# Transformer block chain: self and cross attention, GEGLU, second attention, feed-forward

A Trainium2 kernel in raw Bass, and a series of changes to it. Each change is traced through the code, then its result is given.

The kernel runs five phases, `SELF`, `CROSS`, `GEGLU`, `CROSS2` and `FFN`, over 2048 rows cut into eight groups of 256. TensorE, ScalarE, VectorE, GpSimd and the sync queue each walk the same groups, and a group also prepares work for one, two or three groups ahead. PSUM holds three rotating `stage` banks, the four banks of `scp` and `out0p`; `stage_for` lets TensorE refill a `stage` bank once the copy of the use three places earlier has been counted. `Counts` replays the intended order in Python and gives the semaphore value that each wait names, so an engine must increment in exactly that order. Operands of the large matmuls are split into a high part and a rest, and `three` sums three products.

## The inputs

The reference program's inputs, by name, type and shape:

~~~text
x: float32 [32, 64, 128]
ctx_768: float32 [32, 64, 96]
L0_xattn_Wq1: float32 [128, 1024]
L0_xattn_Wk1: float32 [128, 1024]
L0_xattn_Wv1: float32 [128, 1024]
L0_xattn_Wo1: float32 [1024, 128]
L0_xattn_bo1: float32 [128]
L0_xattn_Wq2: float32 [128, 1024]
L0_xattn_Wk2: float32 [96, 1024]
L0_xattn_Wv2: float32 [96, 1024]
L0_xattn_Wo2: float32 [1024, 128]
L0_xattn_bo2: float32 [128]
L0_xattn_Wp: float32 [128, 1024]
L0_xattn_bp: float32 [1024]
L0_xattn_Wf: float32 [512, 128]
L0_xattn_bf: float32 [128]
L0_xattn_g1: float32 [128]
L0_xattn_b1: float32 [128]
L0_xattn_g2: float32 [128]
L0_xattn_b2: float32 [128]
L0_xattn_g3: float32 [128]
L0_xattn_b3: float32 [128]
L1_xattn_Wq: float32 [128, 128]
L1_xattn_bq: float32 [128]
L1_xattn_Wk: float32 [96, 128]
L1_xattn_bk: float32 [128]
L1_xattn_Wv: float32 [96, 128]
L1_xattn_bv: float32 [128]
L1_xattn_Wo: float32 [128, 128]
L1_xattn_bo: float32 [128]
L1_xattn_ln_g: float32 [128]
L1_xattn_ln_b: float32 [128]
L1_xattn_W1: float32 [128, 512]
L1_xattn_b1: float32 [512]
L1_xattn_W2: float32 [512, 128]
L1_xattn_b2: float32 [128]
~~~

## The kernel

This version passes the check below. Parts that the changes do not touch are left out, as marked.

~~~python
import concourse.bass as bass
from concourse import mybir
from contextlib import ExitStack
F32 = mybir.dt.float32
F32R = mybir.dt.float32r
ACT = mybir.ActivationFunctionType
ALU = mybir.AluOpType
AX = mybir.AxisListType
B, N, D, C = 32, 64, 128, 96
H, DH = 16, 64
H1 = D // H
FF = 4 * D
EPS = 1e-5
ROWS = 128
TILES = B * N // ROWS
T = 2
GB = T * ROWS // N
GR = T * ROWS
GROUPS = TILES // T
PAIRS = H // 2
BANK = 512
SELF, CROSS, GEGLU, CROSS2, FFN = range(5)
PHASES = 5
WARM_UP = 8
WITH_CTX = (CROSS, CROSS2)
PROJ_BY_DVE = (5, 7)
def copiers(kind, i):
    if kind == "proj":
        return (0, 1) if i in PROJ_BY_DVE else (1, 0)
    if kind == "val":
        return 1, 1
    if kind == "av":
        return (1, 0) if i % 2 == 0 else (0, 1)
    if kind in ("x", "qk", "at", "up1", "pt"):
        return 1, 0
    return 0, 1
class Step:
# ... lines 38 to 45 left out
    def before(self):
        if self.first > 0:
            return Step(self.phase, self.first - 1, self.turn, self.turns)
        return Step(SELF, GROUPS - 1) if self.phase == CROSS else None
    def is_group(self, phase, first):
        return self.turn is None and self.phase == phase and self.first == first
    def at(self, scale, offset=0):
        if self.turn is None:
            return self.first * scale + offset
        return self.turn * (2 * scale) + (self.first * scale + offset)
class Counts:
# ... lines 57 to 65 left out
    def tick(self, name, key, n=1):
        self.total[name] = self.total.get(name, 0) + n
        self.value[(name, *key)] = self.total[name]
    def use(self, kind, p, g, i=0, staged=True):
        self.tick("full", (kind, p, g, i))
        for name, n in zip(("act", "dve"), copiers("up1" if kind == "up" and p == FFN else kind, i)):
            self.tick(name, (kind, p, g, i), n)
        if staged:
            self.uses.append((kind, p, g, i))
    def x(self, p, g):
        if p != CROSS2:
            for name in ("stats", "mean", "rstd", "biased"):
                self.tick(name, (p, g))
            if p in (SELF, CROSS) or (p == GEGLU and g < 2):
                self.tick("centred", (p, g))
            if p == FFN:
                self.tick("summed2", (p, g))
        self.tick("normed", (p, g))
        if p != CROSS2:
            self.tick("high", (p, g))
            self.tick("rest", (p, g))
        if p in WITH_CTX:
            self.tick(f"ctx{g % 2}", (p, g), 16)
            self.tick("ctx_turned", (p, g))
        self.use("x", p, g)
# ... lines 91 to 100 left out
    def qk(self, p, g):
        self.use("qk", p, g)
        self.tick("masked", (p, g))
    def group(self, p, g):
# ... lines 105 to 122 left out
            for i in (2, 3):
                self.use("av", p, g, i)
            self.tick("out0", (p, g))
            self.tick("added", (p, g))
        elif p == CROSS2:
            last = one.phase != CROSS2
            if g > 0:
                for i in (2, 3):
                    self.use("pt", p, g - 1, i)
            if not last:
                self.qk(p, g + 1)
                self.use("v", p, g + 1)
                self.x(two.phase, two.first)
            self.tick("scores", (p, g))
            for t in range(T):
                self.softmax(p, g, t)
            for i in (0, 1):
                self.use("pt", p, g, i)
            if g > 0:
                self.use("at", p, g - 1)
                self.use("wo", p, g - 1)
            for name in ("out0", "norm", "atted"):
                self.tick(name, (p, g))
            if last:
                for i in (2, 3):
                    self.use("pt", p, g, i)
                self.p(one.phase, one.first, (0, 1))
                self.x(two.phase, two.first)
                self.use("at", p, g)
                self.p(one.phase, one.first, (2, 3))
                self.use("wo", p, g)
        else:
            if one:
                self.p(one.phase, one.first, (0, 1))
# ... lines 157 to 161 left out
    def softmax(self, p, g, t):
        for name in ("max", "shifted", "exp"):
            self.tick(name, (p, g, t))
        if p != CROSS2:
            for name in ("scores", "sums", "recip", "probs"):
                self.tick(name, (p, g, t))
# ... lines 168 to 180 left out
    def at(self, name, step, *rest, kind=None):
        head = (name,) if kind is None else (name, kind)
        tail = rest if kind is None else (rest or (0,))
        return self.linear(lambda g: self.value[(*head, step.phase, g, *tail)], step)
    def start_of(self, name, step):
        return self.linear(lambda g: self.start[(name, step.phase, g)], step)
    def bank(self, kind, step, i=0):
        return self.uses.index((kind, step.phase, step.first, i)) % 3
def attention_blocks(nc, w, out):
    cnt = Counts()
    ctx = ExitStack()
    with ctx:
        def sb(name, shape, dt=F32):
            return ctx.enter_context(nc.sbuf_tensor(name, shape, dt))
        def ps(name, shape):
            return ctx.enter_context(nc.psum_tensor(name, shape, F32))
        def sem(name):
            return ctx.enter_context(nc.semaphore(name))
# ... lines 199 to 252 left out
        BIAS = 100
        FIRST_VECTORS = {G1: "L0_xattn_g1", B1_: "L0_xattn_b1", BIAS + BO1: "L0_xattn_bo1"}
        VECTORS = {G2: "L0_xattn_g2", B2_: "L0_xattn_b2", G3: "L0_xattn_g3", B3_: "L0_xattn_b3", G4: "L1_xattn_ln_g",
# ... lines 256 to 314 left out
        def each_group(eng, body, looks_far=False):
            for p in range(PHASES):
# ... lines 317 to 321 left out
                for g in range(lead):
                    body(Step(p, g))
                turns = (GROUPS - tail - lead) // 2
                with eng.Fori(0, turns) as turn:
                    body(Step(p, lead, turn, turns))
                    body(Step(p, lead + 1, turn, turns))
                for g in range(GROUPS - tail, GROUPS):
                    body(Step(p, g))
        def own_bank(kind, step):
            return kind == "down" or (kind == "up" and step.first >= 1) or \
                (kind == "x" and (step.first < 2 if step.phase == CROSS2 else step.first >= 2 and step.phase in (GEGLU, FFN)))
        def home(kind, step, i=0):
            if kind == "av" and i < 2:
                return scp[:, i, :]
            if not own_bank(kind, step):
                return stage[cnt.bank(kind, step, i)]
            if kind == "down":
                return scp[:, 2 + step.parity, :]
            if kind == "x":
                return scp[:, 1, :]
            end = (cnt.start[("uses", step.phase, 0)] - 1) % 3
            return (stage[(end + 1) % 3], stage[(end + 2) % 3], out0p, stage[end])[i]
        def far(s):
            starts = s.turn is None and s.first == GROUPS - 1 and s.phase in (CROSS, CROSS2)
            three = s.ahead(3) if starts or s.phase in (GEGLU, FFN) else None
            return three if three and three.phase in (GEGLU, FFN) else None
        def masked_keys(s):
            return masked_k[:, s.parity, :, :].rearrange("p (b h) n -> p b h n", b=GB)
        def quarters(t):
            return scp[:, :, t * 4 * N:(t + 1) * 4 * N].rearrange("p r (h n) -> p r h n", n=N)
# ... lines 352 to 373 left out
        def _(sp):
# ... lines 375 to 405 left out
            for p in WITH_CTX:
                for g in range(2):
                    if p == CROSS2:
                        sp.wait_ge(ctx_turned, cnt.at("ctx_turned", Step(CROSS, GROUPS - 2 + g)))
                    load_ctx(Step(p, g))
                with sp.Fori(0, GROUPS // 2 - 1) as turn:
                    for g in range(2):
                        sp.wait_ge(ctx_turned, cnt.at("ctx_turned", Step(p, g, turn, GROUPS // 2 - 1)))
                        load_ctx(Step(p, g + 2, turn, GROUPS // 2 - 1))
            o = out.rearrange("b n d -> (b n) d").rearrange("(t p) d -> p t d", p=ROWS)
            def store(step):
                sp.wait_ge(dve, cnt.at("dve", step, kind="down"))
                sp.dma_start(o[:, bass.ds(step.at(T), T), :],
                             row_slice(rows2, step, 0, T).rearrange("p (t d) -> p t d", d=D)).then_inc(stored, 16)
# ... lines 420 to 423 left out
            store(Step(FFN, GROUPS - 1))
            sp.wait_ge(stored, 16 * GROUPS)
        @block.tensor
        def _(pe):
            def stage_for(group, kind, step, i=0):
                n = cnt.uses.index((kind, step.phase, step.first, i))
                bank = home(kind, step, i)
                if own_bank(kind, step):
                    if kind == "up" and i == 3:
                        pe.wait_ge(dve, cnt.start_of("dve", group))
                    return bank
                if kind == "up" and i == 2 and step.is_group(GEGLU, 1):
                    pe.wait_ge(added, cnt.at("added", Step(CROSS, GROUPS - 1)))
                if group is not None and (group.phase in (GEGLU, FFN) or group.is_group(CROSS2, 0)):
                    into = n - cnt.start[("uses", group.phase, group.first)]
                    if into == 2 and cnt.uses[n - 3][0] != "down":
                        pe.wait_ge(dve, cnt.start_of("dve", group))
                    if into < 3:
                        return bank
                elif group is None and n < 3:
                    return bank
                kind, p, g, i = cnt.uses[n - 3]
                turn, turns = (group.turn, group.turns) if group is not None else (None, 1)
                a, v = copiers("up1" if kind == "up" and p == FFN else kind, i)
                if a:
                    pe.wait_ge(act, cnt.at("act", Step(p, g, turn, turns), i, kind=kind))
                if v:
                    pe.wait_ge(dve, cnt.at("dve", Step(p, g, turn, turns), i, kind=kind))
                return bank
            def three(dst, weights, moving, start=True):
                (wh, wr), (mh, mr) = weights, moving
                nc.tensor.matmul(dst, wh, mh, start=start, stop=False)
                nc.tensor.matmul(dst, wh, mr, start=False, stop=False)
                return nc.tensor.matmul(dst, wr, mh, start=False, stop=True)
            def x_step(s, group):
                bank = stage_for(group, "x", s)
                pe.wait_ge(normed, cnt.at("normed", s))
                if s.phase in WITH_CTX:
                    pe.wait_ge(ctx_loaded[s.parity], cnt.at(f"ctx{s.parity}", s))
                    for t in range(T):
                        last = nc.tensor.transpose(bank[0:C, GR + t * ROWS:GR + (t + 1) * ROWS],
                                                   ctx_in[s.parity][:, t, :], ident[:, :])
                    last.then_inc(ctx_turned, 1)
                for t in range(T):
                    last = nc.tensor.transpose(bank[:, t * ROWS:(t + 1) * ROWS], xn[:, t, :], ident[:, :])
                last.then_inc(full, 1)
            def proj_step(s, group, which=range(8)):
                if which[0] == 0:
                    pe.wait_ge(rest, cnt.at("rest", s))
                for i in which:
                    if s.is_group(SELF, 0) and i % 2 == 0:
                        pe.wait_ge(rest_self, 1 + i // 2)
                    if s.is_group(CROSS, 0) and i % 4 == 0:
                        pe.wait_ge(rest_cross, 1 + i // 4)
                    weights, moving, k = ((wq_s, src[s.parity], D), (wk_s, keys_of(s), kdim[s.phase]))[i // 4]
                    bank = stage_for(group, "proj", s, i)
                    for e in range(2):
                        a = 2 * (i % 4) + e
                        last = three(bank[:, e * GR:(e + 1) * GR],
                                     [m[0:k, a * 128:(a + 1) * 128] for m in weights[s.phase]],
                                     [m[0:k, :] for m in moving])
                    last.then_inc(full, 1)
            def p_step(s, group, which=range(4)):
                par = s.parity
                if s.phase == CROSS2:
                    qk_step(s, group)
                    v_step(s, group)
                    return
                if which[0] == 0:
                    pe.wait_ge(rest, cnt.at("rest", s))
                if s.turn is None and s.first == 0 and which[0] == 0:
                    pe.wait_ge(rest_w, 1 if s.phase == GEGLU else 2)
                for i in which:
                    bank = stage_for(group, "up", s, i)
                    if s.phase == GEGLU:
                        three(bank[:, 0:GR], [m[:, i * 128:(i + 1) * 128] for m in wp_s], [m[:, :] for m in src[par]])
                        last = three(bank[:, GR:2 * GR], [m[:, FF + i * 128:FF + (i + 1) * 128] for m in wp_s],
                                     [m[:, :] for m in src[par]])
                    else:
                        last = three(bank[:, 0:GR], [m[:, i * 128:(i + 1) * 128] for m in w1_s],
                                     [m[:, :] for m in src[par]])
                    last.then_inc(full, 1)
# ... lines 506 to 521 left out
            def scores_step(s, t):
                if t == 0:
                    pe.wait_ge(act, cnt.at("act", s, 7, kind="proj"))
                    pe.wait_ge(dve, cnt.at("dve", s, PROJ_BY_DVE[-1], kind="proj"))
                    if s.before():
                        pe.wait_ge(act, cnt.at("act", s.before(), 0, kind="av"))
                        pe.wait_ge(dve, cnt.at("dve", s.before(), 1, kind="av"))
                for a in range(PAIRS):
                    for e in range(2):
                        h = slice(64 * e, 64 * e + 64)
                        for b in range(2):
                            n = slice((2 * t + b) * N, (2 * t + b + 1) * N)
                            last = nc.tensor.matmul(scp[64 * b:64 * b + 64, 2 * t + e, a * N:(a + 1) * N],
                                                    heads_of[0][h, a, n], heads_of[1][h, a, n], start=True, stop=True)
                last.then_inc(scores, 1)
            def cross2_scores_step(s, before):
                if before is None:
                    pe.wait_ge(act, cnt.at("act", Step(CROSS2, 1), kind="x"))
                    pe.wait_ge(dve, cnt.at("dve", Step(GEGLU, GROUPS - 1), kind="down"))
                else:
                    pe.wait_ge(shifted, cnt.at("shifted", before, 1))
                pe.wait_ge(masked, cnt.at("masked", s))
                for t in range(T):
                    for b in range(2):
                        for r in range(4):
                            q = slice(32 * r, 32 * r + 32)
                            last = nc.tensor.matmul(scp[64 * b:64 * b + 64, r, t * 4 * N:(t + 1) * 4 * N],
                                                    qT[s.parity][q, (2 * t + b) * N:(2 * t + b + 1) * N],
                                                    masked_keys(s)[q, 2 * t + b, :, :], start=True, stop=True)
                last.then_inc(scores, 1)
            def val_step(s, which):
                k = kdim[s.phase]
                if s.is_group(SELF, 0):
                    pe.wait_ge(rest_self, 5)
                if s.is_group(CROSS, 0):
# ... lines 557 to 561 left out
                                 [m[0:k, :].rearrange("p (m i d) -> p m i d", i=2, d=2 * DH)[:, :, i, :]
                                  for m in wv_s[s.phase]])
                    last.then_inc(full, 1)
            def turn_step(s, t):
                pe.wait_ge(probs, cnt.at("probs", s, t))
                for c in range(2):
                    for q in range(4):
                        a = 4 * c + q
                        last = nc.tensor.transpose(scp[:, 2 * t + c, q * 128:(q + 1) * 128],
                                                   pr[t][:, a * 128:(a + 1) * 128], ident[:, :])
                    last.then_inc(turned, 1)
            def cross2_turn_step(s, t):
                pe.wait_ge(exped, cnt.at("exp", s, t))
                for c in range(2):
                    bank = stage_for(s, "pt", s, 2 * t + c)
                    for q in range(4):
                        a = 4 * c + q
                        last = nc.tensor.transpose(bank[:, q * 128:(q + 1) * 128],
                                                   pr[t][:, a * 128:(a + 1) * 128], ident[:, :])
                    last.then_inc(full, 1)
            def av_step(s, t):
                if t == 0:
                    banks = [home("av", s, i) for i in range(2)]
                else:
                    banks = [stage_for(s, "av", s, 2 + i) for i in range(2)]
                pe.wait_ge(act, cnt.at("act", s, 2 * t + 1, kind="val"))
                pe.wait_ge(dve, cnt.at("dve", s, 2 * t + 1, kind="val"))
                pe.wait_ge(pt_act, cnt.at("pt_act", s, t, 0))
                pe.wait_ge(pt_dve, cnt.at("pt_dve", s, t))
# ... lines 591 to 601 left out
            def out_step(s, t):
                before = s.before()
                if t == 0 and before:
                    pe.wait_ge(added, cnt.at("added", before))
                if t == 0 and s.turn is None and s.first == 0:
                    pe.wait_ge(loaded_w[s.phase]["o"], 16)
                pe.wait_ge(act, cnt.at("act", s, 2 * t, kind="av"))
                pe.wait_ge(dve, cnt.at("dve", s, 2 * t + 1, kind="av"))
                for a in range(PAIRS):
                    last = nc.tensor.matmul(out0p[:, t * D:(t + 1) * D], ot[:, a // 2, a % 2, t, :],
                                            wo_w[s.phase][:, a, :], start=(a == 0), stop=(a == PAIRS - 1))
                if t == 1:
                    last.then_inc(out0, 1)
            def cross2_out_step(s, t):
                if t == 0:
                    pe.wait_ge(dve, cnt.at("dve", s, kind="v"))
                v = 2 * (H1 + 1)
                for a in range(PAIRS):
                    if a % 4 == 0:
                        pe.wait_ge(act, cnt.at("act", s, 2 * t + a // 4, kind="pt"))
                    for b in range(2):
                        last = nc.tensor.matmul(out0p[64 * b:64 * b + 64, (t * PAIRS + a) * v:(t * PAIRS + a + 1) * v],
                                                pt[t][:, a, 64 * b:64 * b + 64],
                                                vb[s.parity][:, 2 * t + b, a, :], start=True, stop=True)
                if t == 1:
                    last.then_inc(out0, 1)
            def at_step(s, group):
                bank = stage_for(group, "at", s)
                pe.wait_ge(atted, cnt.at("atted", s))
                for t in range(T):
                    last = nc.tensor.transpose(bank[:, t * ROWS:(t + 1) * ROWS], att[:, t, :], ident[:, :])
                last.then_inc(full, 1)
            def wo_step(s, group):
                bank = stage_for(group, "wo", s)
                pe.wait_ge(act, cnt.at("act", s, kind="at"))
                for t in range(T):
                    last = nc.tensor.matmul(bank[:, t * D:(t + 1) * D], attT[:, t * ROWS:(t + 1) * ROWS],
                                            wo1[:, :], start=True, stop=True)
                last.then_inc(full, 1)
            def group(s):
                one, two = s.ahead(1), s.ahead(2)
                if s.phase in (GEGLU, FFN) or s.is_group(CROSS2, 0):
                    pe.wait_ge(act, cnt.start_of("act", s))
                    pe.wait_ge(dve, cnt.start_of("dve", s) - 1)
                if s.phase in (SELF, CROSS):
                    before, last = s.before(), one.phase == GEGLU
# ... lines 648 to 665 left out
                    if last:
                        p_step(one, s, (2, 3))
                    x_step(two, s)
                    av_step(s, 1)
                    if last:
                        out_step(s, 0)
                        out_step(s, 1)
                elif s.phase == CROSS2:
                    before, last = s.before(), one.phase != CROSS2
                    if before:
                        cross2_turn_step(before, 1)
                    if not last:
                        qk_step(one, s)
                    if before:
                        cross2_out_step(before, 1)
                    if not last:
                        v_step(one, s)
                        x_step(two, s)
                    cross2_turn_step(s, 0)
                    if before:
                        at_step(before, s)
                    cross2_out_step(s, 0)
                    if before:
                        wo_step(before, s)
                    if not last:
                        cross2_scores_step(one, s)
                    else:
                        cross2_turn_step(s, 1)
                        p_step(one, s, (0, 1))
                        cross2_out_step(s, 1)
                        x_step(two, s)
                        at_step(s, s)
                        p_step(one, s, (2, 3))
                        wo_step(s, s)
                else:
                    if one:
                        p_step(one, s, (0, 1))
                    if two:
                        x_step(two, s)
                    if one and one.phase == s.phase:
                        p_step(one, s, (2, 3))
                    bank = home("down", s)
                    wd = wf if s.phase == GEGLU else w2
                    for t in range(T):
                        for i in range(FF // 128):
                            last = nc.tensor.matmul(bank[:, t * D:(t + 1) * D],
                                                    hid[s.parity][:, i, t * ROWS:(t + 1) * ROWS], wd[:, i, :],
                                                    start=(i == 0), stop=(i == FF // 128 - 1))
                    last.then_inc(full, 1)
                    if one and one.phase == CROSS2:
                        cross2_scores_step(one, None)
            pe.wait_ge(made_ident, 2)
            for _ in range(WARM_UP):
                nc.tensor.matmul(out0p[:, 0:128], ident[:, :], ident[:, :], start=True, stop=True)
            x_step(Step(SELF, 0), None)
            proj_step(Step(SELF, 0), None, range(4))
            x_step(Step(SELF, 1), None)
            proj_step(Step(SELF, 0), None, range(4, 8))
            each_group(pe, group)
        @block.scalar
        def _(sc):
            def copy(dst, s):
                return nc.scalar.activation(dst, s, ACT.Copy)
            def x_step(s):
                sc.wait_ge(full, cnt.at("full", s, kind="x"))
                bank = home("x", s)
                if s.phase == CROSS2:
                    last = copy(xT[s.parity][:, :], bank[:, 0:GR])
                else:
                    g = {SELF: G1, CROSS: G2, GEGLU: G3, FFN: G4}[s.phase]
                    if s.is_group(CROSS, 0):
                        sc.wait_ge(loaded_small, 16 * len(VECTORS))
                    last = nc.scalar.activation(xT[s.parity][:, :], bank[:, 0:GR], ACT.Identity,
                                                scale=cols[:, g:g + 1], bias=cols[:, g + 1:g + 2])
                if s.phase in WITH_CTX:
                    last = copy(cT[s.parity][:, :], bank[0:C, GR:2 * GR])
                last.then_inc(act, 1)
                if s.phase == CROSS2:
                    return
                sc.wait_ge(act, cnt.at("act", s, kind="x"))
                last = copy(src[s.parity][0][:, :], xT[s.parity][:, :])
                if s.phase == CROSS:
                    last = copy(ctx_src[s.parity][0][:, :], cT[s.parity][:, :])
                last.then_inc(high, 1)
            def p_step(s, which=range(4)):
                par = s.parity
                if s.phase in (SELF, CROSS):
                    for i in which:
                        if i in PROJ_BY_DVE:
                            continue
                        sc.wait_ge(full, cnt.at("full", s, i, kind="proj"))
                        copy(*proj_copy(s, i)).then_inc(act, 1)
                elif s.phase == CROSS2:
                    sc.wait_ge(full, cnt.at("full", s, kind="qk"))
                    bank = home("qk", s)
                    nc.scalar.activation(qT[par][:, :], bank[:, 0:GR], ACT.Identity, bias=cols[:, BQ:BQ + 1])
                    nc.scalar.activation(kT[par][:, :], bank[:, GR:2 * GR], ACT.Identity,
                                         bias=cols[:, BK:BK + 1]).then_inc(act, 1)
                else:
                    for i in which:
                        sc.wait_ge(full, cnt.at("full", s, i, kind="up"))
                        bank = home("up", s, i)
                        if s.phase == GEGLU:
                            if i >= 2:
                                sc.wait_ge(dve, cnt.at("dve", s, i - 2, kind="up"))
                            nc.scalar.activation(ge[i % 2][:, :], bank[:, GR:2 * GR], ACT.Gelu,
                                                 bias=cols[:, BP + 4 + i:BP + 5 + i]).then_inc(gelued, 1)
                        else:
                            nc.scalar.activation(hid[par][:, i, :], bank[:, 0:GR], ACT.Gelu,
                                                 bias=cols[:, BF1 + i:BF1 + i + 1]).then_inc(act, 1)
            def exp_step(s, t):
                sc.wait_ge(shifted, cnt.at("shifted", s, t))
                nc.scalar.activation(pr[t][:, :], pr[t][:, :], ACT.Exp, scale=scale[s.phase]).then_inc(exped, 1)
            def load_table(function):
                nc.scalar.activation(seen_act[:, :], ident[:, 0:1], function)
# ... lines 781 to 783 left out
            def cross2_pt_step(s, t):
                for c in range(2):
                    sc.wait_ge(full, cnt.at("full", s, 2 * t + c, kind="pt"))
                    copy(pt[t][:, 4 * c:4 * c + 4, :],
                         home("pt", s, 2 * t + c)[:, :].rearrange("p (q n) -> p q n", q=4)).then_inc(act, 1)
# ... lines 789 to 801 left out
            def at_step(s):
                sc.wait_ge(full, cnt.at("full", s, kind="at"))
                copy(attT[:, :], home("at", s)[:, 0:GR]).then_inc(act, 1)
            def group(s):
                one, two = s.ahead(1), s.ahead(2)
                if s.phase in (SELF, CROSS):
# ... lines 808 to 829 left out
                    if s.is_group(SELF, 1):
                        high_step(CROSS, "k", high_cross)
                    if s.is_group(SELF, GROUPS - 2):
                        high_step(CROSS, "v", high_cross)
                    if s.is_group(CROSS, 0):
                        sc.wait_ge(loaded_ffn, 16 * 8)
                        copy(wp_s[0][:, :], wp[:, :]).then_inc(high_w, 1)
                    if s.is_group(CROSS, 1):
                        copy(w1_s[0][:, :], w1[:, :]).then_inc(high_w, 1)
                    av_step(s, 1)
                elif s.phase == CROSS2:
                    before, last = s.before(), one.phase != CROSS2
                    if before:
                        cross2_pt_step(before, 1)
                    if not last:
                        p_step(one)
                    exp_step(s, 0)
                    if not last:
                        x_step(two)
                    cross2_pt_step(s, 0)
                    if before:
                        at_step(before)
                    exp_step(s, 1)
                    if last:
                        cross2_pt_step(s, 1)
                        load_table(ACT.Gelu)
                        p_step(one, (0, 1))
                        x_step(two)
                        at_step(s)
                        p_step(one, (2, 3))
                else:
                    if one:
                        p_step(one, (0, 1))
                    if two:
                        x_step(two)
                    if one and one.phase == s.phase:
                        p_step(one, (2, 3))
# ... lines 867 to 881 left out
        def _(ve):
# ... lines 883 to 887 left out
            def stats_step(s):
# ... lines 889 to 898 left out
                nc.vector.tensor_scalar(veps[s.parity][:, :], mv[s.parity][:, :, 1], EPS, None, ALU.add)\
                    .then_inc(epsed, 1)
            def norm_step(s, turned=None):
                if turned:
                    ve.wait_ge(full, cnt.at("full", turned, kind="x"))
                if s.phase == CROSS2:
                    nc.vector.tensor_copy(xn[:, :, :], row_slice(rows, s, 0, T).rearrange("p (t d) -> p t d", t=T))\
                        .then_inc(normed, 1)
                    return
                ve.wait_ge(rooted, cnt.at("rstd", s))
                buf = rows2 if s.phase == FFN else rows
                for t in range(T):
                    last = nc.vector.tensor_scalar(xn[:, t, :], row_slice(buf, s, t), mv[s.parity][:, t, 0:1],
                                                   rstd[s.parity][:, t:t + 1], ALU.subtract, ALU.mult)
                last.then_inc(normed, 1)
            def p_step(s, which=range(4)):
                par = s.parity
                if s.phase in (SELF, CROSS):
                    for i in which:
                        if i not in PROJ_BY_DVE:
                            continue
                        ve.wait_ge(full, cnt.at("full", s, i, kind="proj"))
                        nc.vector.tensor_copy(*proj_copy(s, i)).then_inc(dve, 1)
                elif s.phase == CROSS2 and which[0] == 0:
                    ve.wait_ge(full, cnt.at("full", s, kind="v"))
                    bank = home("v", s)
                    for e in range(2):
                        h = slice(64 * e, 64 * e + 64)
                        v = bank[h, 0:GB * N].rearrange("p (b a d) -> p b a d", b=GB, d=H1)
                        vv = bias[h, BV, :].rearrange("p (a e d) -> p a e d", e=2, d=H1)[:, None, :, e, :]
                        last = nc.vector.tensor_tensor(vb[par][h, :, :, e * (H1 + 1):e * (H1 + 1) + H1], v,
                                                       vv.to_broadcast([64, GB, PAIRS, H1]), ALU.add)
                    last.then_inc(dve, 1)
                elif s.phase == GEGLU:
                    for i in which:
                        ve.wait_ge(gelued, cnt.at("gelu", s, i))
                        bank = home("up", s, i)
                        nc.vector.scalar_tensor_tensor(hid[par][:, i, :], bank[:, 0:GR], cols[:, BP + i:BP + i + 1],
                                                       ge[i % 2][:, :], op0=ALU.add, op1=ALU.mult).then_inc(dve, 1)
            def max_step(s, t):
                ve.wait_ge(scores, cnt.at("scores", s, t))
# ... lines 940 to 946 left out
            def cross2_max_step(s, t):
                ve.wait_ge(scores, cnt.at("scores", s))
                nc.vector.tensor_reduce(mx[:, t, :].rearrange("p (r h) -> p r h", h=4), quarters(t), AX.X, ALU.max)\
                    .then_inc(maxed, 1)
            def cross2_shift_step(s, t, before):
                if t == 1 and before:
                    ve.wait_ge(full, cnt.at("full", before, 3, kind="pt"))
                ve.wait_ge(maxed, cnt.at("max", s, t))
                nc.vector.tensor_tensor(pr[t][:, :].rearrange("p (r h n) -> p r h n", r=4, n=N), quarters(t),
                                        mx[:, t, :].rearrange("p (r h) -> p r h", h=4)[:, :, :, None]
                                        .to_broadcast([ROWS, 4, 4, N]), ALU.subtract).then_inc(shifted, 1)
            def cross2_norm_step(s):
                ve.wait_ge(out0, cnt.at("out0", s))
                o = out0p[:, 0:T * H * (H1 + 1)].rearrange("p (x v) -> p x v", v=H1 + 1)
                r = rc[:, :, :].rearrange("p t h -> p (t h)")[:, :, None]
                nc.vector.reciprocal(r, o[:, :, H1:H1 + 1]).then_inc(normr, 1)
                ve.wait_ge(normr, cnt.at("norm", s))
                nc.vector.tensor_tensor(att[:, :, :].rearrange("p t (h v) -> p (t h) v", v=H1), o[:, :, 0:H1],
                                        r.to_broadcast([ROWS, T * H, H1]), ALU.mult).then_inc(atted, 1)
            def sum_step(s, t):
                ve.wait_ge(exped, cnt.at("exp", s, t))
                nc.vector.tensor_reduce(sm[:, t, :], halves(pr[t][:, :]), AX.X, ALU.add).then_inc(summed, 1)
                ve.wait_ge(summed, cnt.at("sums", s, t))
                nc.vector.reciprocal(rc[:, t, :], sm[:, t, :]).then_inc(recip, 1)
            def val_step(s, which):
                for u in which:
                    ve.wait_ge(full, cnt.at("full", s, u, kind="val"))
                    nc.vector.tensor_copy(*value_copy(s, u, 1)).then_inc(dve, 1)
            def av_step(s, t):
                ve.wait_ge(full, cnt.at("full", s, 2 * t + 1, kind="av"))
                nc.vector.tensor_copy(*av_copy(s, 2 * t + 1)).then_inc(dve, 1)
            def pt_step(s, t):
                ve.wait_ge(turned, cnt.at("turned", s, t, 1))
                nc.vector.tensor_copy(pt[t][:, 4:8, :],
                                      scp[:, 2 * t + 1, :].rearrange("p (q n) -> p q n", q=4)).then_inc(pt_dve, 1)
            def out_step(s):
                ve.wait_ge(out0, cnt.at("out0", s))
                r = row_slice(rows, s, 0, T)
                nc.vector.tensor_tensor(r, out0p[:, 0:T * D], r, ALU.add).then_inc(added, 1)
            def wo_step(s):
                ve.wait_ge(full, cnt.at("full", s, kind="wo"))
                bank = home("wo", s)
                nc.vector.tensor_tensor(row_slice(rows2, s, 0, T).rearrange("p (t d) -> p t d", t=T),
                                        bank[:, 0:GR].rearrange("p (t d) -> p t d", t=T),
                                        bias[:, None, BO3, :].to_broadcast([ROWS, T, D]), ALU.add).then_inc(dve, 1)
            def group(s):
                one, two = s.ahead(1), s.ahead(2)
                three = far(s)
                if s.phase in (SELF, CROSS):
# ... lines 996 to 1014 left out
                        p_step(one, (2, 3))
                    stats_step(s.ahead(3))
                    av_step(s, 1)
                    if last:
                        out_step(s)
                        norm_step(three, two)
                elif s.phase == CROSS2:
                    before, last = s.before(), one.phase != CROSS2
                    if two.phase == FFN:
                        stats_step(two)
                    cross2_max_step(s, 0)
                    cross2_shift_step(s, 0, before)
                    if two.phase == FFN:
                        norm_step(two, one)
                    cross2_max_step(s, 1)
                    if not last:
                        p_step(one)
                    if before:
                        cross2_norm_step(before)
                    cross2_shift_step(s, 1, before)
                    if before:
                        wo_step(before)
                    if last:
                        stats_step(three)
                        cross2_norm_step(s)
                        wo_step(s)
                        norm_step(three, two)
                else:
                    if two and two.phase != s.phase:
                        norm_step(two)
                    if s.phase == GEGLU:
                        p_step(one, (0,))
                    if three:
                        stats_step(three)
                    if s.phase == GEGLU:
                        p_step(one, (1, 2, 3))
                    if three:
                        norm_step(three, two)
                    ve.wait_ge(full, cnt.at("full", s, kind="down"))
                    if s.phase == GEGLU:
                        ve.wait_ge(biased, cnt.at("biased", s))
# ... lines 1056 to 1058 left out
                    r = row_slice(rows if s.phase == GEGLU else rows2, s, 0, T)
                    nc.vector.tensor_tensor(r, bank[:, 0:GR], r, ALU.add).then_inc(dve, 1)
            ve.wait_ge(loaded_rows[0], 16)
            stats_step(Step(SELF, 0))
# ... lines 1063 to 1079 left out
        def _(gp):
            nc.gpsimd.memset(ident[:, :], 0.0).then_inc(made_ident, 1)
            gp.wait_ge(made_ident, 1)
            nc.gpsimd.affine_select(out=ident[:, :], in_=ident[:, :], compare_op=ALU.not_equal, fill=1.0, base=0,
# ... lines 1084 to 1106 left out
            def rest_step(s):
# ... lines 1108 to 1115 left out
                last.then_inc(rest, 1)
            def norm_step(s, turned):
                if turned:
                    gp.wait_ge(full, cnt.at("full", turned, kind="x"))
                gp.wait_ge(rooted, cnt.at("rstd", s))
                nc.gpsimd.tensor_tensor(xn[:, :, :], row_slice(rows, s, 0, T).rearrange("p (t d) -> p t d", t=T),
                                        mv[s.parity][:, :, 0:1].to_broadcast([ROWS, T, D]), ALU.subtract)                    .then_inc(centred, 1)
                gp.wait_ge(centred, cnt.at("centred", s))
                nc.gpsimd.tensor_tensor(xn[:, :, :], xn[:, :, :], rstd[s.parity][:, :, None].to_broadcast([ROWS, T, D]),
                                        ALU.mult).then_inc(normed, 1)
# ... lines 1126 to 1141 left out
            def rows_step(s, turned):
                if s.turn is None and s.first == 2:
                    gp.wait_ge(dve, cnt.at("dve", Step(GEGLU, GROUPS - 1), kind="down"))
                gp.wait_ge(full, cnt.at("full", turned, kind="x"))
                nc.gpsimd.tensor_copy(xn[:, :, :], row_slice(rows, s, 0, T).rearrange("p (t d) -> p t d", t=T))\
# ... lines 1147 to 1210 left out
_OUTS = [((B, N, D), "float32")]
def kernel(**inputs):
# ... lines 1213 to 1218 left out
    for name, value in inputs.items():
        a = _np.ascontiguousarray(value)
        arrays[f"in_{name}_dram"] = a
        aps[name] = nc.dram_tensor(f"in_{name}_dram", a.shape, _mybir.dt.from_np(a.dtype), kind="ExternalInput").ap()
    outs = [nc.dram_tensor(f"out_{i}_dram", shape, _mybir.dt.from_np(_np.dtype(dtype)), kind="ExternalOutput").ap()
# ... lines 1224 to 1228 left out
~~~

## The check

Each version is built for the chip and then run in the instruction-level simulator with its race detector on. The run must end, and the outputs must be finite and agree with the reference within bounds. A version can fail by a data race (a PSUM bank conflict among them), a semaphore race, a deadlock, NaN or inf, wrong values, a read of memory that it has not written, or a refusal by the build. The simulator fills memory that was never written with NaN and refuses most reads of bytes that still belong to an earlier tile.

## Change 1, to the kernel above

~~~diff
--- before.py
+++ after.py
@@ -21,7 +21,7 @@
 BANK = 512
 SELF, CROSS, GEGLU, CROSS2, FFN = range(5)
 PHASES = 5
-WARM_UP = 8
+WARM_UP = 12
 WITH_CTX = (CROSS, CROSS2)
 PROJ_BY_DVE = (5, 7)
 def copiers(kind, i):
@@ -450,6 +450,9 @@
                 if v:
                     pe.wait_ge(dve, cnt.at("dve", Step(p, g, turn, turns), i, kind=kind))
                 return bank
+            def keep_warm(bank, n):
+                for _ in range(n):
+                    nc.tensor.matmul(bank[:, 0:128], ident[:, :], ident[:, :], start=True, stop=True)
             def three(dst, weights, moving, start=True):
                 (wh, wr), (mh, mr) = weights, moving
                 nc.tensor.matmul(dst, wh, mh, start=start, stop=False)
@@ -457,6 +460,8 @@
                 return nc.tensor.matmul(dst, wr, mh, start=False, stop=True)
             def x_step(s, group):
                 bank = stage_for(group, "x", s)
+                if group is not None and group.phase == CROSS2 and s.phase == FFN:
+                    keep_warm(bank, 8)
                 pe.wait_ge(normed, cnt.at("normed", s))
                 if s.phase in WITH_CTX:
                     pe.wait_ge(ctx_loaded[s.parity], cnt.at(f"ctx{s.parity}", s))
@@ -571,9 +576,12 @@
                                                    pr[t][:, a * 128:(a + 1) * 128], ident[:, :])
                     last.then_inc(turned, 1)
             def cross2_turn_step(s, t):
-                pe.wait_ge(exped, cnt.at("exp", s, t))
                 for c in range(2):
                     bank = stage_for(s, "pt", s, 2 * t + c)
+                    if c == 0 and (s.is_group(CROSS2, 0) or (s.is_group(CROSS2, GROUPS - 1) and t == 0)):
+                        keep_warm(bank, 5)
+                    if c == 0:
+                        pe.wait_ge(exped, cnt.at("exp", s, t))
                     for q in range(4):
                         a = 4 * c + q
                         last = nc.tensor.transpose(bank[:, q * 128:(q + 1) * 128],
@@ -615,6 +623,8 @@
             def cross2_out_step(s, t):
                 if t == 0:
                     pe.wait_ge(dve, cnt.at("dve", s, kind="v"))
+                    if s.is_group(CROSS2, 0):
+                        pe.wait_ge(dve, cnt.at("dve", Step(GEGLU, GROUPS - 1), kind="down"))
                 v = 2 * (H1 + 1)
                 for a in range(PAIRS):
                     if a % 4 == 0:
@@ -715,9 +725,9 @@
                     if one and one.phase == CROSS2:
                         cross2_scores_step(one, None)
             pe.wait_ge(made_ident, 2)
-            for _ in range(WARM_UP):
-                nc.tensor.matmul(out0p[:, 0:128], ident[:, :], ident[:, :], start=True, stop=True)
+            keep_warm(out0p, WARM_UP)
             x_step(Step(SELF, 0), None)
+            keep_warm(out0p, WARM_UP)
             proj_step(Step(SELF, 0), None, range(4))
             x_step(Step(SELF, 1), None)
             proj_step(Step(SELF, 0), None, range(4, 8))
~~~

This change adds dummy `keep_warm` matmuls at the start and around CROSS2, takes the bank in `cross2_turn_step` before the wait on `exped`, and adds a `dve` wait in `cross2_out_step`. Two things are to be checked: whether the waits in `stage_for` alone free each bank before `keep_warm` writes it, and whether the new `dve` wait can be met without TensorE's further progress.

FFN groups 0 and 1 fail `own_bank` for `x`, so their banks rotate. `x` of group 0 comes three uses after `pt` 3 of CROSS2 group 5, and `x` of group 1 three after `pt` 3 of group 7; both times `stage_for` waits for ScalarE's copy on `act`. In `cross2_turn_step`, group 0's `pt` 0 follows `qk` of group 1 by three, its `pt` 2 follows `x` of group 2, and group 7's `pt` 0 follows `wo` of group 5. The waits are on `act`, `act` and `dve`. The wait on `exped` guards only the reading of `pr[t]`, and it still precedes the transposes. These overwrite the dummy columns 0 to 127, and the Trainium skill's page "PSUM — Partial Sum Buffer" states that matmuls complete in program order. Each bank is free in time, and at the start nothing has used `out0p` yet.

The new wait in `cross2_out_step` names `down` of GEGLU group 7. `cross2_scores_step(one, None)`, at the end of TensorE's GEGLU group 7, already waits for that same count. TensorE therefore arrives with it met, and nothing further is required.

Verdict: it passes the check.

Result: the version passed the check.

## Change 2, on top of change 1

~~~diff
--- before.py
+++ after.py
@@ -578,8 +578,8 @@
             def cross2_turn_step(s, t):
                 for c in range(2):
                     bank = stage_for(s, "pt", s, 2 * t + c)
-                    if c == 0 and (s.is_group(CROSS2, 0) or (s.is_group(CROSS2, GROUPS - 1) and t == 0)):
-                        keep_warm(bank, 5)
+                    if c == 0 and s.is_group(CROSS2, GROUPS - 1):
+                        keep_warm(bank, 6)
                     if c == 0:
                         pe.wait_ge(exped, cnt.at("exp", s, t))
                     for q in range(4):
@@ -623,8 +623,6 @@
             def cross2_out_step(s, t):
                 if t == 0:
                     pe.wait_ge(dve, cnt.at("dve", s, kind="v"))
-                    if s.is_group(CROSS2, 0):
-                        pe.wait_ge(dve, cnt.at("dve", Step(GEGLU, GROUPS - 1), kind="down"))
                 v = 2 * (H1 + 1)
                 for a in range(PAIRS):
                     if a % 4 == 0:
~~~

This change limits the dummy matmuls in `cross2_turn_step` to the last CROSS2 group, six for each `t`, and removes the `dve` wait on the last GEGLU `down` from `cross2_out_step`. Two things are to be checked: whether the remaining waits order that `down` read before any write that could disturb it, and whether `stage_for` frees the bank before `keep_warm` writes it for both values of `t`.

`home` puts `down` of GEGLU group 7, whose parity is 1, into `scp[:, 3, :]`. The next writer there is `cross2_scores_step` for CROSS2 group 0, which waits for `cnt.at("dve", Step(GEGLU, GROUPS - 1), kind="down")`, the very count VectorE raises with its add of that bank. `cross2_out_step` writes `out0p`, where no `down` lives, and it runs after those scores on TensorE, so the removed line asked for a count already seen. The `down` read is ordered without it.

In CROSS2 group 7 the uses run `pt` 2 and 3 of group 6, `pt` 0 and 1 of group 7, `at`, `wo`, then `pt` 2 and 3. For `t` 0, `pt` 0 is three uses after `wo` of group 5, so `stage_for` waits for VectorE's `dve`. For `t` 1, `pt` 2 is three uses after `pt` 1, so it waits for ScalarE's `act`, raised in `cross2_pt_step(s, 0)` ahead of `exp_step(s, 1)`. Both banks are drained when `keep_warm` writes columns 0 to 127. The four transposes then cover all 512 columns before `full` rises.

Verdict: it passes the check.

Result: the version passed the check.

## Change 3, on top of change 2

~~~diff
--- before.py
+++ after.py
@@ -542,7 +542,7 @@
             def cross2_scores_step(s, before):
                 if before is None:
                     pe.wait_ge(act, cnt.at("act", Step(CROSS2, 1), kind="x"))
-                    pe.wait_ge(dve, cnt.at("dve", Step(GEGLU, GROUPS - 1), kind="down"))
+                    pe.wait_ge(dve, cnt.at("dve", Step(GEGLU, GROUPS - 2), kind="down"))
                 else:
                     pe.wait_ge(shifted, cnt.at("shifted", before, 1))
                 pe.wait_ge(masked, cnt.at("masked", s))
~~~

In `cross2_scores_step`, the first CROSS2 group's scores now wait on `dve` for the `down` of GEGLU group `GROUPS - 2` instead of `GROUPS - 1`. Two things are to be checked: whether VectorE has read the last `down` from `scp[:, 2 + step.parity, :]` before the scores overwrite that bank, and whether the waits on `act` and `masked` cover everything else the scores need.

`down` of GEGLU group 7 goes to `scp[:, 2 + step.parity, :]` with parity 1, so it fills columns 0 to 255 of bank 3. On VectorE, `dve` counts `down` 6 at n, `v` of CROSS2 group 0 at n+1 and the add of `down` 7 at n+2. The scores now wait for n only. TensorE issues them directly after the `down` matmuls, with `r` running from 0 to 3, so `r` 3 with `t` 0 writes columns 0 to 255 of bank 3.

The other waits do not reach that read. `act` for `x` of CROSS2 group 1 covers the reading of `scp[:, 1, :]` and, earlier on ScalarE, the copy of `qT`; `masked` covers the keys; n covers `down` 6 in bank 2. VectorE meanwhile waits on `full` and `biased` before adding `down` 7.

Nothing orders VectorE's read of bank 3 against TensorE's later write there, which can also destroy the sums. The Trainium skill's page "PSUM — Partial Sum Buffer" makes two engines on one bank and quadrant a collision. The accesses conflict on `scp`.

Verdict: it fails with a data race.

Result: the version failed with a data race.

~~~text
PsumBankConflict: PSUM bank conflict (core 0): DVE READ(scp) and the earlier PE WRITE(scp) both use PSUM bank 3, partitions 0-31, and nothing orders them: the earlier instruction is PE instruction #3886 and engine DVE is only synchronized with PE instructions through #3882. Two engines may not access one 2048-byte PSUM bank within the same 32-partition quadrant at the same time, reads included and whether or not their bytes overlap (here partitions 0-63 on PE and 0-127 on DVE): the bank is one single-ported RAM per partition and the hardware does not arbitrate. On trn2 the NEFF runs to completion and NRT reports TRAINIUM_NC_ERROR_TYPE_PSUM_COLLISION (NRT_EXEC_COMPLETED_WITH_ERR, code 1004), a colliding read can return corrupted data and a colliding Activation or DVE write is mostly dropped; measured for every pairing of a PE write, an Activation read or write and a DVE read or write in one block, clean across quadrants and across banks. Order the two with a semaphore wait, or put them on different banks. (neuron-cc's scheduler fences such pairs, in a pass concourse does not run; Tile serializes the accesses to each PSUM bank.)
[cut]
~~~

## Change 4, to the kernel above

~~~diff
--- before.py
+++ after.py
@@ -336,6 +336,8 @@
             if not own_bank(kind, step):
                 return stage[cnt.bank(kind, step, i)]
             if kind == "down":
+                if step.is_group(GEGLU, GROUPS - 1):
+                    return out0p
                 return scp[:, 2 + step.parity, :]
             if kind == "x":
                 return scp[:, 1, :]
@@ -450,6 +452,9 @@
                 if v:
                     pe.wait_ge(dve, cnt.at("dve", Step(p, g, turn, turns), i, kind=kind))
                 return bank
+            def keep_warm(bank, n):
+                for _ in range(n):
+                    nc.tensor.matmul(bank[:, 0:128], ident[:, :], ident[:, :], start=True, stop=True)
             def three(dst, weights, moving, start=True):
                 (wh, wr), (mh, mr) = weights, moving
                 nc.tensor.matmul(dst, wh, mh, start=start, stop=False)
~~~

This change makes `home` return `out0p` for the last GEGLU group's `down` result and defines a helper, `keep_warm`, that nothing calls. Two things are to be checked: whether the `up` result held in `out0p` has been fully read before that `down` is written there, and whether VectorE has read the `down` before `cross2_out_step` of the first CROSS2 group writes `out0p`.

For GEGLU groups from 1 on, `home` gives `up` slice 2 the bank `out0p`. Group 7's slice is written during group 6. ScalarE's Gelu reads its second half and raises `gelued`; VectorE waits for that, reads the first half and raises `dve`. VectorE's increments in group 6 are the four `up` products, then `down` 6. On entering group 7 TensorE runs `pe.wait_ge(dve, cnt.start_of("dve", s) - 1)`, a count that already includes all four products. Until `down` it fills only `stage` banks and `scp[:, 1, :]`, so `out0p` is drained when `down` writes its 256 columns.

After `down`, TensorE calls `cross2_scores_step(one, None)`. Its wait is `cnt.at("dve", Step(GEGLU, GROUPS - 1), kind="down")`, which VectorE raises with the add that reads this result. `cross2_out_step` for CROSS2 group 0 is issued behind that wait on the same engine. Its 288 columns in `out0p` therefore come after the read. `keep_warm` emits no instruction, and bank 3 of `scp` merely stays idle for this `down`.

Verdict: it passes the check.

Result: the version passed the check.
